# A change to a kernel

A Trainium2 kernel in raw Bass. Each change is traced through the code before it is run; then its result is given, and at the end why.

## The inputs

The reference program's inputs, by name, type and shape:

~~~text
x: float32 [128, 64, 256]
adj: float32 [64, 64]
L0_gnn_W1: float32 [512, 256]
L0_gnn_b1: float32 [512]
L0_gnn_g1: float32 [512]
L0_gnn_be1: float32 [512]
L0_gnn_W2: float32 [256, 512]
L0_gnn_b2: float32 [256]
L0_gnn_g2: float32 [256]
L0_gnn_be2: float32 [256]
L1_gnn_Wc: float32 [256, 256]
L1_gnn_bc: float32 [256]
L1_gnn_g1: float32 [256]
L1_gnn_be1: float32 [256]
L1_gnn_Wq: float32 [256, 256]
L1_gnn_Wk: float32 [256, 256]
L1_gnn_Wv: float32 [256, 256]
L1_gnn_Wo: float32 [256, 256]
L1_gnn_bo: float32 [256]
L1_gnn_g2: float32 [256]
L1_gnn_be2: float32 [256]
L1_gnn_W1: float32 [256, 512]
L1_gnn_b1: float32 [512]
L1_gnn_W2: float32 [512, 256]
L1_gnn_b2: float32 [256]
L1_gnn_g3: float32 [256]
L1_gnn_be3: float32 [256]
L2_gnn_Wg0: float32 [256, 256]
L2_gnn_bg0: float32 [256]
L2_gnn_Wg1: float32 [256, 256]
L2_gnn_bg1: float32 [256]
L2_gnn_Wih: float32 [4, 1024, 256]
L2_gnn_Whh: float32 [4, 1024, 256]
L2_gnn_bih: float32 [4, 1024]
L2_gnn_bhh: float32 [4, 1024]
L3_gnn_W: float32 [256, 256]
L3_gnn_a: float32 [512, 1]
~~~

## The kernel

This version passes the check below. Parts that the changes do not touch are left out, as marked.

~~~python
from contextlib import ExitStack
import concourse.bass as bass
from concourse import mybir
F32 = mybir.dt.float32
F16 = mybir.dt.float16
ALU = mybir.AluOpType
ACT = mybir.ActivationFunctionType
AX = mybir.AxisListType
P = 128
BATCH, NODES, DIM = 128, 64, 256
HID = 2 * DIM
HEADS = 4
HEAD_DIM = DIM // HEADS
GATES = 4 * DIM
SKIPS = 4
KT = DIM // P
HT = HID // P
TILE = 512
BLK = TILE // P
TILE_BATCHES = TILE // NODES
TILES = BATCH * NODES // TILE
STREAMS = 2
ROUNDS = TILES // STREAMS
BANKS = 4
EPS = 1e-5
WSCALE = 256.0
UNSCALE = 1.0 / WSCALE
SQUARES = 4
SQUARINGS = SQUARES * (ROUNDS - 1)
MASK_L1, MASK_OFF, MASK_L3 = 1.0e9, 2.0e9, 1.0e30
# ... lines 31 to 35 left out
UNIT = 1408
STAGES = 2
# ... lines 38 to 49 left out
ROWS = ["bc", "g1", "be1", "bo", "g2", "be2", "b2", "g3", "be3", "bg0", "bg1"]
# ... lines 51 to 57 left out
PARTS = 2
# ... lines 59 to 83 left out
def parts(n):
    steps = rounds(n)
    part = -(-len(steps) // PARTS)
# ... lines 87 to 92 left out
HALVES = 2
HALF = BLK // HALVES
HTOK = TILE // HALVES
GATE_I, GATE_F, GATE_G, GATE_O = range(4)
# ... lines 97 to 102 left out
    p, step, first = CELLS[c]
# ... lines 104 to 120 left out
def build(nc, x, adj, adj_t, wpack, w3t, cols, rows, out):
    ctx = ExitStack()
    with ctx:
        def sb(name, shape, dt=F32):
            return ctx.enter_context(nc.sbuf_tensor(name, shape, dt))
        def sem(name):
            return ctx.enter_context(nc.semaphore(name))
# ... lines 128 to 132 left out
        row = sb("row", [P, len(ROWS), DIM])
        ident = sb("ident", [P, P])
        a_bd = sb("a_bd", [P, P])
        at_bd = sb("at_bd", [P, P])
        gcn_t = sb("gcn_t", [P, P])
        cheb_t = sb("cheb_t", [P, P])
        mask1 = sb("mask1", [P, P])
        mask3 = sb("mask3", [P, P])
        lstm_b = sb("lstm_b", [P, SKIPS * GATES // P])
        wa1 = sb("wa1", [P, 2, KT], F16)
        wa2 = sb("wa2", [P, 2, KT, P], F16)
        bn1 = sb("bn1", [P, 2, HT])
        bn2 = sb("bn2", [P, 2, KT])
        small = sb("small", [P, 64])
        setup = sb("setup", [P, 32])
        act_in = [sb(f"act_in_{s}", [P, KT, TILE]) for s in range(STREAMS)]
        xa = [sb(f"xa_{s}", [P, BLK, DIM]) for s in range(STREAMS)]
        t = [sb(f"t_{s}", [P, BLK, DIM]) for s in range(STREAMS)]
        x1 = [sb(f"x1_{s}", [P, BLK, DIM]) for s in range(STREAMS)]
        xb = [sb(f"xb_{s}", [P, BLK, DIM]) for s in range(STREAMS)]
        hl_a = [sb(f"hl_a_{s}", [P, 2, KT, TILE], F16) for s in range(STREAMS)]
        hl_b = [sb(f"hl_b_{s}", [P, 2, KT, TILE], F16) for s in range(STREAMS)]
        pool_mem = [sb(f"pool_mem_{s}", [P, 5 * KT * TILE]) for s in range(STREAMS)]
# ... lines 156 to 162 left out
        sums = sb("sums", [P, HALF * P], F16)
        gbias = sb("gbias", [P, 2, DIM], F16)
        ones_row = sb("ones_row", [P, P], F16)
        abias = sb("abias", [P, 2, DIM], F16)
# ... lines 167 to 169 left out
        bnst1 = sb("bnst1", [P, HT, TILES, 6])
        bnst2 = sb("bnst2", [P, KT, TILES, 6])
        ps = [ctx.enter_context(nc.psum_tensor(f"ps_{s}", [P, BANKS, 512], F32)) for s in range(STREAMS)]
        h_dram = nc.dram_tensor("h_scratch", [TILES, P, HT, TILE], F32, kind="Internal").ap()
        o_dram = nc.dram_tensor("o_scratch", [TILES, P, KT, TILE], F32, kind="Internal").ap()
        x_tiles = x.rearrange("(r s b2 b) n d -> r s (b n) b2 d", r=ROUNDS, s=STREAMS, b=P // NODES)
        out_tiles = out.rearrange("(r s b2 b) n d -> r s (b n) b2 d", r=ROUNDS, s=STREAMS, b=P // NODES)
        h_tiles = h_dram.rearrange("(r s) p m n -> r s p m n", s=STREAMS)
        o_tiles = o_dram.rearrange("(r s) p m n -> r s p m n", s=STREAMS)
# ... lines 179 to 182 left out
        def vec(name, m):
            return col[:, C_AT[name][0] + m:C_AT[name][0] + m + 1]
        def vecs(name):
            a, n = C_AT[name]
            return col[:, a:a + n]
# ... lines 188 to 202 left out
        h_in = [sems(f"h_in_{i}") for i in range(2)]
        x3_in = sems("x3_in")
        used = []
        with ExitStack() as pctx:
            def psem(name):
                used.append(pctx.enter_context(nc.semaphore(name)))
                return used[-1]
            def psems(name):
                return [psem(f"{name}_{s}") for s in range(STREAMS)]
            zeroed = psem("zeroed")
            adj_in = psem("adj_in")
            vec_in = psem("vec_in")
            row_in = psem("row_in")
            w_in = [psem(f"w_in_{b}") for b in range(STAGES)]
            unit_hi = psem("unit_hi")
            unit_lo = psem("unit_lo")
# ... lines 219 to 230 stand in the diff
            hid = [pool_mem[s][:, 0:HT * TILE].rearrange("p (m n) -> p m n", m=HT) for s in range(STREAMS)]
            stage = [pool_mem[b][:, HT * TILE:HT * TILE + UNIT] for b in range(STAGES)]
            first_hid = [pool_mem[s][:, HT * TILE:2 * HT * TILE].rearrange("p (m n) -> p m n", m=HT)
                         for s in range(STREAMS)]
            w3t_sb = t[0]
            ones = x1[0][:, 0, 0:P]
            scaled = x1[0][:, 1, 0:P]
            sym = x1[0][0:NODES, 2, 0:NODES]
# ... lines 239 to 244 stand in the diff
            rsum, csum, diag, deg, dinv = (setup[:, 8 + j:9 + j] for j in range(5))
            lam_r, lam_c = setup[:, 13:14], setup[:, 14:15]
# ... lines 247 to 255 stand in the diff
            def _(sp):
                sp.wait_ge(zeroed, 2)
                for b in range(2):
# ... lines 259 to 301 stand in the diff
                nc.gpsimd.memset(at_bd[:, :], 0.0).then_inc(zeroed, 1)
                nc.gpsimd.memset(ident[:, :], 0.0).then_inc(ident_ok, 1)
                nc.gpsimd.memset(ones, 1.0).then_inc(ident_ok, 1)
                nc.gpsimd.memset(nhalf[:, :], -0.5).then_inc(ident_ok, 1)
                nc.gpsimd.memset(zero[:, :], 0.0).then_inc(ident_ok, 1)
                pool.wait_ge(ident_ok, 4)
                nc.gpsimd.memset(sums[:, :], 0.0)
                nc.gpsimd.memset(gbias[:, :, :], 0.0)
                nc.gpsimd.memset(abias[:, :, :], 0.0)
                nc.gpsimd.memset(ones_row[:, :], 1.0)
                nc.gpsimd.affine_select(out=ident[:, :], in_=ident[:, :], compare_op=ALU.not_equal, fill=1.0, base=0,
# ... lines 313 to 324 stand in the diff
                def unit_high(r, b):
                    act.wait_ge(w_in[b], r * 16 + 16)
                    nc.scalar.activation(w_hi[:, bass.ds(r * (STAGES * UNIT) + b * UNIT, UNIT)], stage[b], ACT.Copy,
                                         scale=WSCALE).then_inc(unit_hi, 1)
                def agg_high(s, n):
                    act.wait_ge(agg_ps[s], n)
                    nc.scalar.copy(hl_a[s][:, 0, :, :], by_feature(s, 0)).then_inc(agg_hi[s], 1)
                def hid_bias(s, n):
                    act.wait_ge(hid_stored[s], n * 16 - 15)
                    act.wait_ge(hid_stats[s], n)
                    for m in range(HT):
# ... lines 336 to 343 stand in the diff
                    for s in range(STREAMS):
                        unit_high(r + 1, s)
                        hid_bias(s, r + 1)
                for s in range(STREAMS):
                    agg_high(s, ROUNDS)
                for s in range(STREAMS):
                    hid_bias(s, ROUNDS)
            @block.tensor
            def _(pe):
                pe.wait_ge(step, 6)
# ... lines 354 to 371 stand in the diff
                    pe.wait_ge(hid_out[s], n * HT - HT + 1)
                    for f in range(KT):
                        for b in range(BLK):
                            mm = nc.tensor.matmul(ps[s][:, f, b * P:(b + 1) * P], xa[s][:, b, f * P:(f + 1) * P],
                                                  gcn_t[:, :], start=True, stop=True)
                    mm.then_inc(agg_ps[s], 1)
                def hidden(s, n, ms):
                    agg = hl_a[s]
                    for m in ms:
                        if m == 0:
                            pe.wait_ge(agg_lo[s], n)
                        if hid_bank[s][m] in hid_bank[s][:m]:
                            pe.wait_ge(hid_out[s], n * HT - HT + 2)
                        for k in range(KT):
                            mm = product(ps[s][:, hid_bank[s][m], :], weight("l0_w1", k, m * P, P),
                                         (agg[:, 0, k, :], agg[:, 1, k, :]), k == 0, k == KT - 1)
                        mm.then_inc(hid_ps[s], 1)
                pe.wait_ge(step, 7)
                with pe.Fori(0, ROUNDS - 1) as r:
# ... lines 391 to 411 stand in the diff
                    nc.vector.scalar_tensor_tensor(w_lo[:, part], stage[b], WSCALE, w_hi[:, part], ALU.mult,
                                                   ALU.subtract).then_inc(unit_lo, 1)
                dve.wait_ge(adj_in, 64)
                dve.wait_ge(ident_ok, 5)
                nc.vector.reduce_sum(rsum, a_bd[:, :], axis=AX.X).then_inc(step, 1)
                nc.vector.reduce_sum(csum, at_bd[:, :], axis=AX.X).then_inc(step, 1)
                nc.vector.tensor_tensor_reduce(junk_full, a_bd[:, :], ident[:, :], 1.0, 0.0, ALU.mult, ALU.add,
                                               diag).then_inc(step, 1)
                dve.wait_ge(step, 3)
                nc.vector.scalar_tensor_tensor(deg, rsum, 1.0, csum, ALU.add, ALU.add).then_inc(step, 1)
                dve.wait_ge(step, 4)
                nc.vector.tensor_tensor(deg, deg, diag, ALU.subtract).then_inc(step, 1)
                dve.wait_ge(pow_ok, 1)
                nc.vector.tensor_tensor(junk_full, a_bd[:, :], ident[:, :], ALU.add).then_inc(sq_ready, 1)
                dve.wait_ge(sq_ready, 1)
# ... lines 427 to 482 stand in the diff
                        .then_inc(agg_lo[s], 1)
                def hid_stat(s, r, ms):
                    for m in ms:
                        dve.wait_ge(hid_out[s], r * HT + m + 2)
                        st = nc.vector.bn_stats(bnst1[:, m, bass.ds(r * STREAMS + s, 1), :]
                                                .rearrange("p o c -> p (o c)"), hid[s][:, m, :])
                    if HT - 1 in ms:
                        st.then_inc(hid_stats[s], 1)
                with dve.Fori(0, ROUNDS - 1) as r:
# ... lines 492 to 565 stand in the diff
                for done in used:
                    sp.sem_clear(done)
                def store(s, n):
# ... lines 569 to 578 stand in the diff
                            sp.wait_ge(rel_lo[s], (r * 2 + i - 1) * HT)
                            sp.dma_start(hid[i][s], h_tiles[bass.ds(r * 2 + i, 1), s].rearrange("o p m n -> (o p) m n"))\
# ... lines 581 to 591 stand in the diff
                    act.wait_ge(h_in[i][s], r * 16 + 16)
                    nc.scalar.activation(hid[i][s][:, 0, :], hid[i][s][:, 0, :], ACT.Identity, bias=bn1[:, 1, 0:1],
                                         scale=bn1[:, 0, 0:1]).then_inc(aff_act[s], 1)
# ... lines 595 to 603 left out
                def out_bias(s, n):
                    act.wait_ge(o_ps[s], n + 1)
                    act.wait_ge(o_stored[s], n * 16 - 15)
                    act.wait_ge(o_stats[s], n)
                    for m in range(KT):
                        nc.scalar.activation(act_in[s][:, m, :], ps[s][:, m, :], ACT.Identity, bias=vec("b2", m),
                                             scale=UNSCALE).then_inc(o_out[s], 1)
                for s in range(STREAMS):
                    nc.scalar.activation(small[:, 40 + s:41 + s], ident[:, 0:1], ACT.Copy).then_inc(o_out[s], 1)
# ... lines 613 to 632 left out
                    high(s, ROUNDS // 2 - 1, 1)
                    out_bias(s, ROUNDS - 1)
                for s in range(STREAMS):
# ... lines 636 to 642 stand in the diff
            def _(dve):
                for s in range(STREAMS):
                    nc.vector.memset(small[:, 42 + s:43 + s], 0.0).then_inc(o_stats[s], 1)
                    nc.vector.memset(small[:, 44 + s:45 + s], 0.0).then_inc(o_stored[s], 1)
                    nc.vector.memset(small[:, 46 + s:47 + s], 0.0).then_inc(o_ps[s], 1)
                def affine(s, r, i):
                    dve.wait_ge(h_in[i][s], r * 16 + 16)
                    for m in range(1, HT):
                        nc.vector.tensor_scalar(hid[i][s][:, m, :], hid[i][s][:, m, :], bn1[:, 0, m:m + 1],
                                                bn1[:, 1, m:m + 1], ALU.mult, ALU.add).then_inc(aff_dve[s], 1)
# ... lines 653 to 658 left out
                def out_stat(s, r):
                    for m in range(KT):
                        dve.wait_ge(o_out[s], r * KT + m + 2)
                        st = nc.vector.bn_stats(bnst2[:, m, bass.ds(r * STREAMS + s, 1), :]
                                                .rearrange("p o c -> p (o c)"), act_in[s][:, m, :])
                    st.then_inc(o_stats[s], 1)
# ... lines 665 to 669 left out
                with dve.Fori(0, ROUNDS // 2 - 1) as r:
# ... lines 671 to 675 left out
                    out_stat(1, r * 2)
                    affine(1, r + 1, 0)
                    low(0, r + 1, 0)
                    out_stat(0, r * 2 + 1)
                    affine(0, r + 1, 1)
                    low(1, r + 1, 0)
                    out_stat(1, r * 2 + 1)
                affine(1, ROUNDS // 2 - 1, 1)
# ... lines 684 to 704 stand in the diff
                def second(s, n):
                    pe.wait_ge(o_out[s], n * KT - KT + 1)
                    for k in range(HT):
                        pe.wait_ge(rel_lo[s], n * HT - (HT - 1 - k))
                        half = hl[s][k // KT]
                        for m in range(KT):
                            mm = product(ps[s][:, m, :], weight("l0_w2", k, m * P, P),
                                         (half[:, 0, k % KT, :], half[:, 1, k % KT, :]), k == 0, k == HT - 1)
# ... lines 713 to 716 left out
        with ExitStack() as pctx:
            def psems(name):
                return [pctx.enter_context(nc.semaphore(f"{name}_{s}")) for s in range(STREAMS)]
            class Signal:
                def __init__(self, name, order, ahead=0):
                    self.order = order.split()
                    self.ahead = ahead
                    self.sems = [[pctx.enter_context(nc.semaphore(f"{name}_{h}_{s}")) for h in range(HALVES)]
# ... lines 725 to 727 left out
                def at(self, s, n, h, which):
                    each = len(self.order)
                    return self.sems[s][h], n * each + self.ahead * each - (each - 1 - self.order.index(which))
                def before(self, s, n, h, which):
                    each = len(self.order)
                    return self.sems[s][h], n * each - (each - 1 - self.order.index(which))
            x_in = x3_in
            o_in, out_stored, y_ok = psems("o_in"), psems("out_stored"), psems("y_ok")
# ... lines 736 to 805 left out
            part = [[m[:, h * 2560:(h + 1) * 2560] for h in range(HALVES)] for m in mem]
# ... lines 807 to 833 left out
            def step_of(name):
                base, _, h = name.partition(".")
                return base, int(h or 0)
# ... lines 837 to 869 stand in the diff
            def _(pe):
                def turn_back(s, n, h, src, bank, which):
                    for b in range(HALF):
                        at_b = (h * HALF + b) * P
                        for f in range(KT):
                            mm = nc.tensor.transpose(tok(s, bank)[:, b, f * P:(f + 1) * P], src[:, f, at_b:at_b + P],
                                                     ident[:, :])
# ... lines 877 to 1080 left out
                with pe.Fori(1, ROUNDS) as r:
                    for some in parts(r):
                        with pe.Fori(0, 1):
                            for name, s, n in some:
                                run(name, s, n)
                for name, s, n in closing():
                    run(name, s, n)
# ... lines 1088 to 1094 stand in the diff
                def ln_apply(s, n, h):
                    act.wait_ge(*ln_out.at(s, n, h, "l3.nmr"))
                    for b in range(h * HALF, (h + 1) * HALF):
                        op = nc.scalar.activation(xb[s][:, b, :], t[s][:, b, :], ACT.Identity, bias=nmr[s][:, b:b + 1],
                                                  scale=rstd[s][:, b:b + 1])
                    op.then_inc(gat_ok.of(s, h), 1)
                def high(s, n, h, which):
                    src = fea(s, FEAT_BANK[which][h])
                    act.wait_ge(*feat_ps.at(s, n, h, which))
# ... lines 1104 to 1251 left out
            @block.vector
            def _(dve):
                for s in range(STREAMS):
                    for h in range(HALVES):
# ... lines 1256 to 1261 stand in the diff
                    nc.vector.memset(hold[:, held[0]:held[0] + 1], 0.0)
                    held[0] += 1
                def ln(s, n, h, j, last):
                    last.then_inc(ln_step.of(s, h), 1)
                    dve.wait_ge(*ln_step.at(s, n, h, f"{j}.t"))
                    for b in range(h * HALF, (h + 1) * HALF):
                        op = nc.vector.bn_stats(stats[s][:, b, :], t[s][:, b, :])
# ... lines 1269 to 1299 left out
                def add_y(s, n, h):
                    dve.wait_ge(x_in[s], n * 16)
# ... lines 1302 to 1305 left out
                def low(s, n, h, which):
                    dve.wait_ge(*feat_hi.at(s, n, h, which))
# ... lines 1308 to 1524 left out
~~~

## The check

Each version is built for the chip and then run in the instruction-level simulator with its race detector on. The run must end, and the outputs must be finite and agree with the reference within bounds. A version can fail by a data race, a semaphore race, a deadlock, NaN or inf, wrong values, a read of memory that it has not written, or a refusal by the build. The simulator fills memory that was never written with NaN and refuses most reads of bytes that still belong to an earlier tile. The race detector takes semaphore waits and drains, with what follows from them, as order. Queue order serves between TensorE's matmuls and transposes, except in the row-tile case below; on another engine it does not order a compute instruction's write after an earlier compute instruction's read, whatever the distance. It also counts as data races, when nothing orders them, two engines on one PSUM bank and 32-partition quadrant, reads included; two matmuls from different row tiles of one tiling mode into one bank and quadrant; and two Pool instructions in which different Q7 cores both read or both write the same 16 partitions, the cores being counted from each operand's start partition. A wait on an engine's compute instruction covers its earlier compute instructions. Most reads of SBUF or PSUM bytes last written under another tensor's name are refused, padding included.

## Change 1, to the kernel above

~~~diff
--- before.py
+++ after.py
@@ -219,12 +219,13 @@
             ident_ok = psem("ident_ok")
             step = psem("step")
             rows_ok = psem("rows_ok")
+            inv_ok = psem("inv_ok")
+            begun = psem("square_begun")
+            set_ok = psem("set_ok")
             pow_ok = psem("pow_ok")
             gcn_ps = psem("gcn_ps")
             sq_ps = psem("sq_ps")
             sq_ready = psem("sq_ready")
-            lam_ps = psem("lam_ps")
-            wa_ps = psem("wa_ps")
             x_in, agg_ps, agg_hi, agg_lo, hid_ps, hid_out, hid_stats, hid_stored = (
                 psems(n) for n in ("p1_x_in", "agg_ps", "agg_hi", "agg_lo", "hid_ps", "hid_out", "hid_stats", "hid_stored"))
             bn_step, bn_pow = psem("bn1_step"), psem("bn1_pow")
@@ -239,6 +240,7 @@
             powr = x1[0][0:NODES, 3, 0:NODES]
             junk = x1[1][0:NODES, 0, 0:NODES]
             junk_full = x1[1][:, 1, 0:P]
+            scaled_row = xb[1][:, :, :]
             tr_part = setup[0:NODES, 0:1]
             inv_tr = setup[0:NODES, 1:2]
             lam_part = setup[0:NODES, 2:4]
@@ -247,9 +249,8 @@
             lam_v = setup[:, 16:18]
             wa_f = setup[:, 20:20 + 2 * KT]
             spare = ps[1][:, BANKS - 1, :]
-            SUMS = spare[:, 2 * P:3 * P]
-            SQ, TR, LAM, WA, GCN = (spare[0:NODES, 0:NODES], spare[:, 64:65], spare[:, 66:68], spare[:, 72:72 + 2 * KT],
-                                    spare[:, P:2 * P])
+            SQ, TR, LAM, WA = spare[0:NODES, 0:NODES], spare[:, 64:65], spare[:, 66:68], spare[:, 72:72 + 2 * KT]
+            GCN, SUMS = (ps[0][:, BANKS - 1, j * P:(j + 1) * P] for j in range(2))
             hid_bank = [[2, 3, 0, 1], [2, 0, 1, 2]]
             block = pctx.enter_context(nc.Block())
             @block.sync
@@ -259,43 +260,42 @@
                     d = slice(b * NODES, (b + 1) * NODES)
                     sp.dma_start(a_bd[d, d], adj).then_inc(adj_in, 16)
                     sp.dma_start(at_bd[d, d], adj_t).then_inc(adj_in, 16)
+                for s in range(STREAMS):
+                    sp.dma_start(xa[s][:, :, :], x_tiles[1, s]).then_inc(x_in[s], 16)
+                sp.dma_start(stage[0], wpack[:, 0:UNIT]).then_inc(w_in[0], 16)
                 sp.dma_start(col[:, :], cols).then_inc(vec_in, 16)
+                sp.dma_start(stage[1], wpack[:, UNIT:2 * UNIT]).then_inc(w_in[1], 16)
                 sp.dma_start(w3t_sb[:, 0:KT, :], w3t).then_inc(vec_in, 16)
-                sp.dma_start(stage[0], wpack[:, 0:UNIT]).then_inc(w_in[0], 16)
-                for s in range(STREAMS):
-                    sp.dma_start(xa[s][:, :, :], x_tiles[0, s]).then_inc(x_in[s], 16)
-                sp.dma_start(stage[1], wpack[:, UNIT:2 * UNIT]).then_inc(w_in[1], 16)
                 sp.dma_start(row[:, :, :], rows.partition_broadcast(P)).then_inc(row_in, 16)
                 def store(s, n):
                     sp.wait_ge(hid_out[s], n * HT + 1)
-                    sp.dma_start(h_tiles[bass.ds(n - 1, 1), s].rearrange("o p m n -> (o p) m n"), hid[s])\
+                    sp.dma_start(h_tiles[bass.ds(n, 1), s].rearrange("o p m n -> (o p) m n"), hid[s])\
                         .then_inc(hid_stored[s], 16)
                 def load_unit(r, b):
                     sp.wait_ge(unit_lo, r * STAGES + b - (STAGES - 1))
                     sp.dma_start(stage[b], wpack[:, bass.ds(r * (STAGES * UNIT) + b * UNIT, UNIT)]).then_inc(w_in[b], 16)
-                def load_x(s, r):
+                def load_x(s, r, tile):
                     sp.wait_ge(agg_ps[s], r)
-                    sp.dma_start(xa[s][:, :, :], x_tiles[bass.ds(r, 1), s].rearrange("o p b d -> (o p) b d"))\
+                    sp.dma_start(xa[s][:, :, :], x_tiles[bass.ds(tile, 1), s].rearrange("o p b d -> (o p) b d"))\
                         .then_inc(x_in[s], 16)
                 for b in range(STAGES):
                     load_unit(1, b)
                 with sp.Fori(1, ROUNDS - 1) as r:
                     for s in range(STREAMS):
-                        load_x(s, r)
+                        load_x(s, r, r + 1)
                     for s in range(STREAMS):
                         load_unit(r + 1, s)
                         store(s, r)
                 for s in range(STREAMS):
-                    load_x(s, ROUNDS - 1)
-                for n in (ROUNDS - 1, ROUNDS):
-                    for s in range(STREAMS):
-                        store(s, n)
+                    load_x(s, ROUNDS - 1, 0)
+                for s in range(STREAMS):
+                    store(s, ROUNDS - 1)
                 for s in range(STREAMS):
                     sp.wait_ge(unit_lo, UNITS)
                     sp.wait_ge(hid_stored[s], 17)
-                    sp.dma_start(first_hid[s], h_tiles[0, s]).then_inc(h_in[0][s], 16)
-                for s in range(STREAMS):
-                    sp.wait_ge(hid_stored[s], 16 * ROUNDS + 1)
+                    sp.dma_start(first_hid[s], h_tiles[1, s]).then_inc(h_in[1][s], 16)
+                for s in range(STREAMS):
+                    sp.wait_ge(hid_stored[s], 16 * (ROUNDS - 1) + 1)
             @block.gpsimd
             def _(pool):
                 nc.gpsimd.memset(a_bd[:, :], 0.0).then_inc(zeroed, 1)
@@ -313,12 +313,47 @@
                                         pattern=[[-1, P]], channel_multiplier=1).then_inc(ident_ok, 1)
                 pool.wait_ge(step, 5)
                 nc.gpsimd.tensor_tensor(dinv, deg, nhalf[:, 0:1], ALU.pow).then_inc(pow_ok, 1)
-                pool.wait_ge(bn_step, HT + 1)
+                pool.wait_ge(adj_in, 64)
+                nc.gpsimd.tensor_scalar(mask1[:, :], a_bd[:, :], 0.0, MASK_L1, ALU.is_le, ALU.mult).then_inc(set_ok, 1)
+                nc.gpsimd.tensor_scalar(mask3[:, :], a_bd[:, :], 0.0, MASK_L3, ALU.is_equal, ALU.mult).then_inc(set_ok, 1)
+                pool.wait_ge(set_ok, 2)
+                nc.gpsimd.memset(mask1[0:NODES, NODES:P], MASK_OFF).then_inc(set_ok, 1)
+                pool.wait_ge(set_ok, 3)
+                nc.gpsimd.memset(mask1[NODES:P, 0:NODES], MASK_OFF).then_inc(set_ok, 1)
+                pool.wait_ge(set_ok, 4)
+                pool.wait_ge(vec_in, 32)
+                nc.gpsimd.tensor_tensor(lstm_b[:, :], vecs("bih"), vecs("bhh"), ALU.add).then_inc(set_ok, 1)
+                pool.wait_ge(set_ok, 5)
+                for g in (GATE_I, GATE_F, GATE_O):
+                    part = lstm_b[:, :].rearrange("p (w g k) -> p w g k", g=4, k=KT)[:, :, g, :]
+                    half = nc.gpsimd.tensor_scalar(part, part, 0.5, None, ALU.mult)
+                half.then_inc(set_ok, 1)
+                pool.wait_ge(set_ok, 6)
+                pool.wait_ge(row_in, 16)
+                g0 = ROWS.index("bg0")
+                for j, name in enumerate(("bo", "b2")):
+                    nc.gpsimd.tensor_scalar(scaled_row[:, j, :], row[:, ROWS.index(name), :], WSCALE, None, ALU.mult)
+                nc.gpsimd.tensor_scalar(scaled_row[:, 2:4, :], row[:, g0:g0 + 2, :], WSCALE, None, ALU.mult).then_inc(set_ok, 1)
+                pool.wait_ge(set_ok, 7)
+                done = 7
+                for p in (0, 32, 64):
+                    one = slice(p, p + 1)
+                    if p < 64:
+                        nc.gpsimd.tensor_copy(abias[one, :, :], scaled_row[one, 0:2, :])
+                    nc.gpsimd.tensor_copy(gbias[one, :, :], scaled_row[one, 2:4, :]).then_inc(set_ok, 1)
+                    done += 1
+                    pool.wait_ge(set_ok, done)
+                one = slice(32, 33)
+                nc.gpsimd.tensor_tensor(abias[one, :, :], scaled_row[one, 0:2, :], abias[one, :, :], ALU.subtract)                    .then_inc(set_ok, 1)
+                pool.wait_ge(set_ok, done + 1)
+                one = slice(64, 65)
+                nc.gpsimd.tensor_tensor(gbias[one, :, :], scaled_row[one, 2:4, :], gbias[one, :, :], ALU.subtract)                    .then_inc(set_ok, 1)
+                pool.wait_ge(set_ok, done + 2)
+                pool.wait_ge(bn_step, 2 * HT + 1)
                 nc.gpsimd.tensor_tensor(small[:, 24:24 + HT], small[:, 16:16 + HT], nhalf[:, 0:HT], ALU.pow)\
                     .then_inc(bn_pow, 1)
             @block.scalar
             def _(act):
-                act.wait_ge(vec_in, 32)
                 act.wait_ge(ident_ok, 5)
                 for s in range(STREAMS):
                     nc.scalar.activation(small[:, 40 + s:41 + s], ident[:, 0:1], ACT.Copy).then_inc(hid_out[s], 1)
@@ -336,8 +371,15 @@
                         act.wait_ge(hid_ps[s], n * HT - (HT - 1 - m))
                         nc.scalar.activation(hid[s][:, m, :], ps[s][:, hid_bank[s][m], :], ACT.Identity,
                                              bias=vec("b1", m), scale=UNSCALE).then_inc(hid_out[s], 1)
-                for b in range(STAGES):
-                    unit_high(0, b)
+                unit_high(0, 0)
+                act.wait_ge(step, 7)
+                for j in range(HALF):
+                    part = slice(j * P, (j + 1) * P)
+                    nc.scalar.copy(sums[0:1, part], SUMS[0:1, :])
+                    nc.scalar.copy(sums[64:65, part], SUMS[64:65, :])
+                    nc.scalar.copy(sums[32:33, part], SUMS[32:33, :]).then_inc(rows_ok, 1)
+                unit_high(0, 1)
+                act.wait_ge(vec_in, 32)
                 with act.Fori(0, ROUNDS - 1) as r:
                     for s in range(STREAMS):
                         agg_high(s, r + 1)
@@ -354,18 +396,11 @@
                 pe.wait_ge(ident_ok, 5)
                 nc.tensor.transpose(GCN, scaled, ident[:, :])
                 nc.tensor.matmul(SUMS, ones, at_bd[:, :], start=True, stop=True).then_inc(gcn_ps, 1)
-                pe.wait_ge(vec_in, 32)
-                pe.wait_ge(unit_lo, 1)
-                for half in range(2):
-                    for kt in range(KT):
-                        for ot in range(KT):
-                            mm = nc.tensor.matmul(WA[:, half * KT + kt:half * KT + kt + 1],
-                                                  w3t_sb[:, ot, kt * P:(kt + 1) * P],
-                                                  vec("a", half * KT + ot), start=(ot == 0), stop=(ot == KT - 1))
-                mm.then_inc(wa_ps, 1)
-                def square(k):
-                    pe.wait_ge(sq_ready, k * 2 + 2)
-                    nc.tensor.matmul(TR, ones[0:NODES, :], tr_part, start=True, stop=True)
+                def square(j, which):
+                    pe.wait_ge(sq_ready, j * 3 + 2 + which)
+                    pe.sem_inc(begun, 1)
+                    if which == 0:
+                        nc.tensor.matmul(TR, ones[0:NODES, :], tr_part, start=True, stop=True)
                     nc.tensor.matmul(SQ, powr, powr, start=True, stop=True).then_inc(sq_ps, 1)
                 def aggregate(s, n):
                     pe.wait_ge(x_in[s], n * 16)
@@ -391,21 +426,28 @@
                     for s in range(STREAMS):
                         aggregate(s, r + 1)
                     for s in range(STREAMS):
-                        square(r * SQUARES + 2 * s)
                         hidden(s, r + 1, range(HT // 2))
-                        square(r * SQUARES + 2 * s + 1)
+                        square(r * STREAMS + s, 0)
                         hidden(s, r + 1, range(HT // 2, HT))
+                        square(r * STREAMS + s, 1)
                 for s in range(STREAMS):
                     aggregate(s, ROUNDS)
                 hidden(0, ROUNDS, range(HT))
-                pe.wait_ge(sq_ready, 2 * SQUARINGS + 3)
-                nc.tensor.matmul(LAM, ones[0:NODES, :], lam_part, start=True, stop=True).then_inc(lam_ps, 1)
+                pe.wait_ge(vec_in, 32)
+                pe.wait_ge(sq_ready, 3 * (SQUARINGS // 2) + 3)
+                nc.tensor.matmul(LAM, ones[0:NODES, :], lam_part, start=True, stop=True)
+                for half in range(2):
+                    for kt in range(KT):
+                        for ot in range(KT):
+                            nc.tensor.matmul(WA[:, half * KT + kt:half * KT + kt + 1], w3t_sb[:, ot, kt * P:(kt + 1) * P],
+                                             vec("a", half * KT + ot), start=(ot == 0), stop=(ot == KT - 1))
                 hidden(1, ROUNDS, range(HT))
             @block.vector
             def _(dve):
                 for s in range(STREAMS):
                     nc.vector.memset(small[:, 42 + s:43 + s], 0.0).then_inc(hid_stats[s], 1)
                     nc.vector.memset(small[:, 44 + s:45 + s], 0.0).then_inc(hid_stored[s], 1)
+                    nc.vector.memset(small[:, 46 + s:47 + s], 0.0).then_inc(h_in[0][s], 16)
                 def unit_low(r, b):
                     part = bass.ds(r * (STAGES * UNIT) + b * UNIT, UNIT)
                     dve.wait_ge(unit_hi, r * STAGES + b + 1)
@@ -427,56 +469,31 @@
                 nc.vector.tensor_scalar(scaled, junk_full, dinv, None, ALU.mult).then_inc(step, 1)
                 dve.wait_ge(gcn_ps, 1)
                 nc.vector.tensor_scalar(gcn_t[:, :], GCN, dinv, None, ALU.mult).then_inc(step, 1)
+                unit_low(0, 0)
+                nc.vector.tensor_tensor(sym, a_bd[0:NODES, 0:NODES], at_bd[0:NODES, 0:NODES], ALU.add).then_inc(step, 1)
+                dve.wait_ge(step, 8)
+                nc.vector.tensor_scalar(sym, sym, 0.5, None, ALU.mult).then_inc(step, 1)
+                dve.wait_ge(step, 9)
+                nc.vector.tensor_copy(powr, sym).then_inc(step, 1)
+                dve.wait_ge(step, 10)
+                nc.vector.tensor_tensor_reduce(junk, powr, powr, 1.0, 0.0, ALU.mult, ALU.add, tr_part)\
+                    .then_inc(sq_ready, 1)
+                dve.wait_ge(rows_ok, HALF)
                 for j in range(HALF):
                     part = slice(j * P, (j + 1) * P)
-                    nc.vector.tensor_copy(sums[0:1, part], SUMS[0:1, :])
-                    nc.vector.tensor_copy(sums[64:65, part], SUMS[64:65, :])
-                    nc.vector.tensor_copy(sums[32:33, part], SUMS[32:33, :]).then_inc(rows_ok, 1)
-                for j in range(HALF):
-                    part = slice(j * P, (j + 1) * P)
-                    dve.wait_ge(rows_ok, j + 1)
-                    nc.vector.tensor_tensor(sums[32:33, part], SUMS[32:33, :], sums[32:33, part], ALU.subtract)\
-                        .then_inc(rows_ok, 1)
-                for b in range(STAGES):
-                    unit_low(0, b)
-                nc.vector.tensor_scalar(mask1[:, :], a_bd[:, :], 0.0, MASK_L1, ALU.is_le, ALU.mult).then_inc(step, 1)
-                nc.vector.tensor_scalar(mask3[:, :], a_bd[:, :], 0.0, MASK_L3, ALU.is_equal, ALU.mult).then_inc(step, 1)
-                dve.wait_ge(step, 9)
-                nc.vector.memset(mask1[0:NODES, NODES:P], MASK_OFF).then_inc(step, 1)
-                nc.vector.memset(mask1[NODES:P, 0:NODES], MASK_OFF).then_inc(step, 1)
-                dve.wait_ge(vec_in, 32)
-                nc.vector.tensor_tensor(lstm_b[:, :], vecs("bih"), vecs("bhh"), ALU.add).then_inc(step, 1)
-                dve.wait_ge(step, 12)
-                for g in (GATE_I, GATE_F, GATE_O):
-                    part = lstm_b[:, :].rearrange("p (w g k) -> p w g k", g=4, k=KT)[:, :, g, :]
-                    half = nc.vector.tensor_scalar(part, part, 0.5, None, ALU.mult)
-                half.then_inc(step, 1)
-                dve.wait_ge(wa_ps, 1)
-                nc.vector.tensor_scalar(wa_f, WA, WSCALE, None, ALU.mult).then_inc(step, 1)
-                dve.wait_ge(step, 14)
-                nc.vector.tensor_copy(wa1[:, 0, :], wa_f[:, 0:KT]).then_inc(step, 1)
-                nc.vector.tensor_copy(wa2[:, 0, :, :], wa_f[:, KT:2 * KT].unsqueeze(2).broadcast_to([P, KT, P]))\
-                    .then_inc(step, 1)
-                dve.wait_ge(step, 16)
-                nc.vector.tensor_tensor(wa1[:, 1, :], wa_f[:, 0:KT], wa1[:, 0, :], ALU.subtract).then_inc(step, 1)
-                nc.vector.tensor_tensor(wa2[:, 1, :, :], wa_f[:, KT:2 * KT].unsqueeze(2).broadcast_to([P, KT, P]),
-                                        wa2[:, 0, :, :], ALU.subtract).then_inc(step, 1)
-                nc.vector.tensor_tensor(sym, a_bd[0:NODES, 0:NODES], at_bd[0:NODES, 0:NODES], ALU.add).then_inc(step, 1)
-                dve.wait_ge(step, 19)
-                nc.vector.tensor_scalar(sym, sym, 0.5, None, ALU.mult).then_inc(step, 1)
-                dve.wait_ge(step, 20)
-                nc.vector.tensor_copy(powr, sym).then_inc(step, 1)
-                dve.wait_ge(step, 21)
-                nc.vector.tensor_tensor_reduce(junk, powr, powr, 1.0, 0.0, ALU.mult, ALU.add, tr_part)\
-                    .then_inc(sq_ready, 1)
-                def square(k):
-                    dve.wait_ge(sq_ps, k + 1)
-                    nc.vector.reciprocal(inv_tr, TR[0:NODES, :]).then_inc(step, 1)
-                    dve.wait_ge(step, k + 22)
-                    nc.vector.tensor_scalar(powr, SQ, inv_tr, None, ALU.mult).then_inc(sq_ready, 1)
-                    dve.wait_ge(sq_ready, k * 2 + 3)
-                    nc.vector.tensor_tensor_reduce(junk, powr, powr, 1.0, 0.0, ALU.mult, ALU.add, tr_part)\
-                        .then_inc(sq_ready, 1)
+                    nc.vector.tensor_tensor(sums[32:33, part], SUMS[32:33, :], sums[32:33, part], ALU.subtract)
+                unit_low(0, 1)
+                def square(j, which):
+                    dve.wait_ge(sq_ps, j * 2 + which + 1)
+                    if which == 0:
+                        nc.vector.reciprocal(inv_tr, TR[0:NODES, :]).then_inc(inv_ok, 1)
+                        dve.wait_ge(inv_ok, j + 1)
+                        nc.vector.tensor_scalar(powr, SQ, inv_tr, None, ALU.mult).then_inc(sq_ready, 1)
+                    else:
+                        nc.vector.tensor_copy(powr, SQ).then_inc(sq_ready, 1)
+                        dve.wait_ge(sq_ready, j * 3 + 4)
+                        nc.vector.tensor_tensor_reduce(junk, powr, powr, 1.0, 0.0, ALU.mult, ALU.add, tr_part)\
+                            .then_inc(sq_ready, 1)
                 def agg_low(s, n):
                     dve.wait_ge(agg_hi[s], n)
                     nc.vector.tensor_tensor(hl_a[s][:, 1, :, :], by_feature(s, 0), hl_a[s][:, 0, :, :], ALU.subtract)\
@@ -492,74 +509,45 @@
                     for s in range(STREAMS):
                         agg_low(s, r + 1)
                     for s in range(STREAMS):
-                        square(r * SQUARES + 2 * s)
                         unit_low(r + 1, s)
                         hid_stat(s, r, range(HT // 2))
-                        square(r * SQUARES + 2 * s + 1)
+                        square(r * STREAMS + s, 0)
                         hid_stat(s, r, range(HT // 2, HT))
+                        square(r * STREAMS + s, 1)
                 for s in range(STREAMS):
                     agg_low(s, ROUNDS)
-                dve.wait_ge(row_in, 16)
-                g0 = ROWS.index("bg0")
-                for p in (0, 32, 64):
-                    one = slice(p, p + 1)
-                    nc.vector.tensor_scalar(gbias[one, :, :], row[one, g0:g0 + 2, :], WSCALE, None, ALU.mult)\
-                        .then_inc(rows_ok, 1)
-                dve.wait_ge(rows_ok, HALVES * HALF + 3)
-                for j, name in enumerate(("bo", "b2")):
-                    nc.vector.tensor_scalar(abias[0:1, j, :], row[0:1, ROWS.index(name), :], WSCALE, None, ALU.mult)
-                    nc.vector.tensor_scalar(abias[32:33, j, :], row[32:33, ROWS.index(name), :], WSCALE, None, ALU.mult)\
-                        .then_inc(rows_ok, 1)
-                one = slice(32, 33)
-                for j, name in enumerate(("bo", "b2")):
-                    dve.wait_ge(rows_ok, HALVES * HALF + 4 + j)
-                    nc.vector.scalar_tensor_tensor(abias[one, j, :], row[one, ROWS.index(name), :], WSCALE, abias[one, j, :],
-                                                   ALU.mult, ALU.subtract).then_inc(rows_ok, 1)
-                one = slice(64, 65)
-                nc.vector.scalar_tensor_tensor(gbias[one, :, :], row[one, g0:g0 + 2, :], WSCALE, gbias[one, :, :], ALU.mult,
-                                               ALU.subtract).then_inc(rows_ok, 1)
-                dve.wait_ge(sq_ready, 2 * SQUARINGS + 2)
+                dve.wait_ge(sq_ready, 3 * (SQUARINGS // 2) + 2)
                 nc.vector.tensor_tensor_reduce(junk, sym, powr, 1.0, 0.0, ALU.mult, ALU.add, lam_part[:, 0:1])\
                     .then_inc(pow_ok, 1)
                 dve.wait_ge(pow_ok, 2)
                 nc.vector.tensor_tensor_reduce(junk, ident[0:NODES, 0:NODES], powr, 1.0, 0.0, ALU.mult, ALU.add,
                                                lam_part[:, 1:2]).then_inc(sq_ready, 1)
                 hid_stat(0, ROUNDS - 1, range(HT))
-                dve.wait_ge(lam_ps, 1)
-                nc.vector.tensor_copy(lam_v, LAM).then_inc(pow_ok, 1)
-                dve.wait_ge(pow_ok, 3)
-                nc.vector.reciprocal(lam_r, lam_v[:, 1:2]).then_inc(pow_ok, 1)
-                dve.wait_ge(pow_ok, 4)
-                nc.vector.tensor_scalar(lam_c, lam_v[:, 0:1], lam_r, 1e-8, ALU.mult, ALU.add).then_inc(pow_ok, 1)
-                dve.wait_ge(pow_ok, 5)
-                nc.vector.reciprocal(lam_r, lam_c).then_inc(pow_ok, 1)
-                dve.wait_ge(pow_ok, 6)
-                nc.vector.tensor_scalar(lam_c, lam_r, 2.0, None, ALU.mult).then_inc(pow_ok, 1)
-                dve.wait_ge(pow_ok, 7)
-                nc.vector.scalar_tensor_tensor(cheb_t[:, :], at_bd[:, :], lam_c, ident[:, :], ALU.mult, ALU.subtract)\
-                    .then_inc(pow_ok, 1)
-                hid_stat(1, ROUNDS - 1, range(HT))
-                for s in range(STREAMS):
-                    dve.wait_ge(hid_stats[s], ROUNDS + 1)
+                dve.wait_ge(hid_stats[0], ROUNDS + 1)
+                dve.wait_ge(hid_stats[1], ROUNDS)
                 for m in range(HT):
+                    dve.wait_ge(hid_out[1], (ROUNDS - 1) * HT + m + 2)
+                    nc.vector.bn_stats(bnst1[:, m, TILES - 1, :], hid[1][:, m, :]).then_inc(bn_step, 1)
+                    dve.wait_ge(bn_step, 2 * m + 1)
                     nc.vector.bn_aggr(small[:, 2 * m:2 * m + 2], bnst1[:, m, :, :].rearrange("p t c -> p (t c)"))\
                         .then_inc(bn_step, 1)
                 m_v = small[:, 0:2 * HT].rearrange("p (m c) -> p m c", c=2)
-                dve.wait_ge(bn_step, HT)
+                dve.wait_ge(bn_step, 2 * HT)
                 nc.vector.tensor_scalar(small[:, 16:16 + HT], m_v[:, :, 1], EPS, None, ALU.add).then_inc(bn_step, 1)
                 dve.wait_ge(bn_pow, 1)
                 nc.vector.tensor_tensor(bn1[:, 0, :], vecs("g1"), small[:, 24:24 + HT], ALU.mult).then_inc(bn_step, 1)
-                dve.wait_ge(bn_step, HT + 2)
+                dve.wait_ge(bn_step, 2 * HT + 2)
                 nc.vector.tensor_tensor(small[:, 32:32 + HT], m_v[:, :, 0], bn1[:, 0, :], ALU.mult).then_inc(bn_step, 1)
-                dve.wait_ge(bn_step, HT + 3)
+                dve.wait_ge(bn_step, 2 * HT + 3)
                 nc.vector.tensor_tensor(bn1[:, 1, :], vecs("be1"), small[:, 32:32 + HT], ALU.subtract).then_inc(bn_step, 1)
         with ExitStack() as pctx:
             aff_act, aff_dve, rel_hi, rel_lo, o_ps, o_out, o_stats, o_stored = (
                 sems(n) for n in ("aff_act", "aff_dve", "rel_hi", "rel_lo", "o_ps", "o_out", "o_stats", "o_stored"))
-            hid = [first_hid, [pool_mem[s][:, 0:HT * TILE].rearrange("p (m n) -> p m n", m=HT) for s in range(STREAMS)]]
+            hid = [hid, first_hid]
             hl = [[hl_a[s], hl_b[s]] for s in range(STREAMS)]
             bn_step = sem("bn2_step")
             bn_pow = sem("bn2_pow")
+            set2_ok = sem("set2_ok")
             block = pctx.enter_context(nc.Block())
             @block.sync
             def _(sp):
@@ -569,10 +557,6 @@
                     sp.wait_ge(o_out[s], n * KT + 1)
                     sp.dma_start(o_tiles[bass.ds(n - 1, 1), s].rearrange("o p m n -> (o p) m n"), act_in[s][:, :, :])\
                         .then_inc(o_stored[s], 16)
-                for s in range(STREAMS):
-                    sp.dma_start(hid[1][s], h_tiles[1, s]).then_inc(h_in[1][s], 16)
-                for s in range(STREAMS):
-                    sp.dma_start(xa[s][:, :, :], x_tiles[0, s]).then_inc(x3_in[s], 16)
                 with sp.Fori(1, ROUNDS // 2) as r:
                     for i in range(2):
                         for s in range(STREAMS):
@@ -581,11 +565,12 @@
                                 .then_inc(h_in[i][s], 16)
                         for s in range(STREAMS):
                             store(s, r * 2 + i - 1)
-                for i in range(2):
-                    for s in range(STREAMS):
-                        store(s, ROUNDS - 1 + i)
-                for s in range(STREAMS):
-                    sp.wait_ge(o_stored[s], 16 * ROUNDS + 1)
+                for s in range(STREAMS):
+                    sp.dma_start(xa[s][:, :, :], x_tiles[ROUNDS - 1, s]).then_inc(x3_in[s], 16)
+                for s in range(STREAMS):
+                    store(s, ROUNDS - 1)
+                for s in range(STREAMS):
+                    sp.wait_ge(o_stored[s], 16 * (ROUNDS - 1) + 1)
             @block.scalar
             def _(act):
                 def affine(s, r, i):
@@ -636,7 +621,7 @@
                     out_bias(s, ROUNDS)
             @block.gpsimd
             def _(pool):
-                pool.wait_ge(bn_step, KT + 1)
+                pool.wait_ge(bn_step, 2 * KT + 1)
                 nc.gpsimd.tensor_tensor(small[:, 24:24 + KT], small[:, 16:16 + KT], nhalf[:, 0:KT], ALU.pow)\
                     .then_inc(bn_pow, 1)
             @block.vector
@@ -684,21 +669,41 @@
                 for s in range(STREAMS):
                     low(s, ROUNDS // 2 - 1, 1)
                     out_stat(s, ROUNDS - 2)
-                for s in range(STREAMS):
-                    out_stat(s, ROUNDS - 1)
-                for s in range(STREAMS):
-                    dve.wait_ge(o_stats[s], ROUNDS + 1)
+                out_stat(0, ROUNDS - 1)
+                nc.vector.tensor_copy(lam_v, LAM).then_inc(set2_ok, 1)
+                nc.vector.tensor_scalar(wa_f, WA, WSCALE, None, ALU.mult).then_inc(set2_ok, 1)
+                dve.wait_ge(set2_ok, 2)
+                nc.vector.reciprocal(lam_r, lam_v[:, 1:2]).then_inc(set2_ok, 1)
+                nc.vector.tensor_copy(wa1[:, 0, :], wa_f[:, 0:KT])
+                nc.vector.tensor_copy(wa2[:, 0, :, :], wa_f[:, KT:2 * KT].unsqueeze(2).broadcast_to([P, KT, P]))\
+                    .then_inc(set2_ok, 1)
+                dve.wait_ge(set2_ok, 4)
+                nc.vector.tensor_scalar(lam_c, lam_v[:, 0:1], lam_r, 1e-8, ALU.mult, ALU.add).then_inc(set2_ok, 1)
+                nc.vector.tensor_tensor(wa1[:, 1, :], wa_f[:, 0:KT], wa1[:, 0, :], ALU.subtract)
+                nc.vector.tensor_tensor(wa2[:, 1, :, :], wa_f[:, KT:2 * KT].unsqueeze(2).broadcast_to([P, KT, P]),
+                                        wa2[:, 0, :, :], ALU.subtract)
+                dve.wait_ge(set2_ok, 5)
+                nc.vector.reciprocal(lam_r, lam_c).then_inc(set2_ok, 1)
+                dve.wait_ge(set2_ok, 6)
+                nc.vector.tensor_scalar(lam_c, lam_r, 2.0, None, ALU.mult).then_inc(set2_ok, 1)
+                dve.wait_ge(set2_ok, 7)
+                nc.vector.scalar_tensor_tensor(cheb_t[:, :], at_bd[:, :], lam_c, ident[:, :], ALU.mult, ALU.subtract)
+                dve.wait_ge(o_stats[0], ROUNDS + 1)
+                dve.wait_ge(o_stats[1], ROUNDS)
                 for m in range(KT):
+                    dve.wait_ge(o_out[1], (ROUNDS - 1) * KT + m + 2)
+                    nc.vector.bn_stats(bnst2[:, m, TILES - 1, :], act_in[1][:, m, :]).then_inc(bn_step, 1)
+                    dve.wait_ge(bn_step, 2 * m + 1)
                     nc.vector.bn_aggr(small[:, 2 * m:2 * m + 2], bnst2[:, m, :, :].rearrange("p t c -> p (t c)"))\
                         .then_inc(bn_step, 1)
                 m_v = small[:, 0:2 * KT].rearrange("p (m c) -> p m c", c=2)
-                dve.wait_ge(bn_step, KT)
+                dve.wait_ge(bn_step, 2 * KT)
                 nc.vector.tensor_scalar(small[:, 16:16 + KT], m_v[:, :, 1], EPS, None, ALU.add).then_inc(bn_step, 1)
                 dve.wait_ge(bn_pow, 1)
                 nc.vector.tensor_tensor(bn2[:, 0, :], vecs("g2"), small[:, 24:24 + KT], ALU.mult).then_inc(bn_step, 1)
-                dve.wait_ge(bn_step, KT + 2)
+                dve.wait_ge(bn_step, 2 * KT + 2)
                 nc.vector.tensor_tensor(small[:, 32:32 + KT], m_v[:, :, 0], bn2[:, 0, :], ALU.mult).then_inc(bn_step, 1)
-                dve.wait_ge(bn_step, KT + 3)
+                dve.wait_ge(bn_step, 2 * KT + 3)
                 nc.vector.tensor_tensor(bn2[:, 1, :], vecs("be2"), small[:, 32:32 + KT], ALU.subtract).then_inc(bn_step, 1)
             @block.tensor
             def _(pe):
@@ -837,33 +842,35 @@
             block = pctx.enter_context(nc.Block())
             @block.sync
             def _(sp):
-                def load_o(s, r):
-                    sp.dma_start(act_in[s][:, :, :], o_tiles[bass.ds(r, 1), s].rearrange("o p m n -> (o p) m n"))\
+                def load_o(s, tile):
+                    sp.dma_start(act_in[s][:, :, :], o_tiles[bass.ds(tile, 1), s].rearrange("o p m n -> (o p) m n"))\
                         .then_inc(o_in[s], 16)
-                def load_x(s, r):
-                    sp.dma_start(xa[s][:, :, :], x_tiles[bass.ds(r, 1), s].rearrange("o p b d -> (o p) b d"))\
+                def load_x(s, tile):
+                    sp.dma_start(xa[s][:, :, :], x_tiles[bass.ds(tile, 1), s].rearrange("o p b d -> (o p) b d"))\
                         .then_inc(x_in[s], 16)
-                def store(s, n):
+                def store(s, n, tile):
                     for h in range(HALVES):
                         sp.wait_ge(*gat_ok.at(s, n, h, "out"))
-                    sp.dma_start(out_tiles[bass.ds(n - 1, 1), s].rearrange("o p b d -> (o p) b d"), xb[s][:, :, :])\
+                    sp.dma_start(out_tiles[bass.ds(tile, 1), s].rearrange("o p b d -> (o p) b d"), xb[s][:, :, :])\
                         .then_inc(out_stored[s], 16)
                 def load_next(s, n):
                     for h in range(HALVES):
                         sp.wait_ge(*tok_ps.at(s, n, h, "y"))
-                    load_o(s, n)
+                    load_o(s, n - 1)
                     for h in range(HALVES):
                         sp.wait_ge(*ln_step.at(s, n, h, "l1.t"))
-                    load_x(s, n)
-                for s in range(STREAMS):
-                    load_o(s, 0)
-                with sp.Fori(1, ROUNDS) as n:
+                    load_x(s, n - 1)
+                for s in range(STREAMS):
+                    load_next(s, 1)
+                for s in range(STREAMS):
+                    store(s, 1, ROUNDS - 1)
+                with sp.Fori(2, ROUNDS) as n:
                     for s in range(STREAMS):
                         load_next(s, n)
                     for s in range(STREAMS):
-                        store(s, n)
-                for s in range(STREAMS):
-                    store(s, ROUNDS)
+                        store(s, n, n - 2)
+                for s in range(STREAMS):
+                    store(s, ROUNDS, ROUNDS - 2)
                 for s in range(STREAMS):
                     sp.wait_ge(out_stored[s], 16 * ROUNDS + 1)
             @block.tensor
@@ -1088,7 +1095,7 @@
             @block.scalar
             def _(act):
                 def norm_y(s, n):
-                    act.wait_ge(o_in[s], n * 16)
+                    act.wait_ge(o_in[s], n * 16 - 15)
                     for m in range(KT):
                         nc.scalar.activation(act_in[s][:, m, :], act_in[s][:, m, :], ACT.Identity,
                                              bias=bn2[:, 1, m:m + 1], scale=bn2[:, 0, m:m + 1]).then_inc(y_ok[s], 1)
@@ -1256,6 +1263,7 @@
                         nc.vector.memset(small[:, 40 + 2 * s + h:41 + 2 * s + h], 0.0).then_inc(banks_free.of(s, h), 1)
                         nc.vector.memset(small[:, 48 + 2 * s + h:49 + 2 * s + h], 0.0).then_inc(gat_ok.of(s, h), len(gat_ok.order))
                     nc.vector.memset(small[:, 44 + s:45 + s], 0.0).then_inc(out_stored[s], 1)
+                    nc.vector.memset(small[:, 52 + s:53 + s], 0.0).then_inc(o_in[s], 1)
                 held = [0]
                 def wait_apart(semaphore, value):
                     dve.wait_ge(semaphore, value)
~~~

### Trace

1. Hunks in order (ROUNDS = 8, HT = 4, KT = 2, HALF = 2, SQUARINGS = 28).
- Semaphores: adds `inv_ok`, `begun`, `set_ok`; drops `lam_ps`, `wa_ps`.
- `scaled_row` aliases `xb[1]`.
- `GCN`, `SUMS` move from `ps[1]` bank 3 to `ps[0]` bank 3.
- SP, phase 1: loads reordered; x tiles 1..7, then 0; the last `h` store is dropped; `first_hid` gets tile 1 on `h_in[1]`.
- Pool: takes over masks, `lstm_b`, `abias`, `gbias` under `set_ok`; `bn_step` wait 9.
- ACT: `vec_in` wait moves later; ACT copies `SUMS` into `sums`.
- PE: `square(j, which)`, `pe.sem_inc(begun, 1)`; WA matmuls move next to LAM.
- DVE, phase 1: `h_in[0]` seeded by 16; new `step`, `sq_ready`, `bn_step` counts; the LAM reader leaves.
- Phase 2: `hid = [hid, first_hid]`; `x3_in` load moves; last `o` store dropped; LAM, WA read under `set2_ok`.
- Phase 3: tile 7 first; `o_in` seeded by 1, wait `n * 16 - 15`.

2. `ps[0]` bank 3, early readers. PE writes `GCN`, `SUMS` and increments `gcn_ps`. DVE waits `gcn_ps >= 1`, reads `GCN`, raising `step` to 7 (three reductions, two `deg` ops, `scaled`, `gcn_t`). ACT waits `step >= 7` before the `SUMS` copies, so it follows both PE and that DVE read. DVE waits `rows_ok >= 2`, the last ACT copy, before the subtracts. ACT and DVE do not meet on the bank.

3. `ps[0]` bank 3, next writer. `hid_bank[0] = [2, 3, 0, 1]`, so `hidden(0, 1)` with m = 1 writes bank 3. Does it follow the DVE subtracts? At m = 0 PE waits `agg_lo[0] >= 1`, incremented by DVE's `agg_low(0, 1)`, which stands after the subtracts in DVE's program. A wait on an engine's compute instruction covers its earlier compute instructions, and the subtracts followed `rows_ok`. Closed by `pe.wait_ge(agg_lo[s], n)`.

4. Squaring counts. Seeds bring `sq_ready` to 1 (`junk_full` add) and 2 (first `tr_part`). PE `square(0,0)` waits 2; DVE waits `sq_ps` 1, reciprocal, `inv_ok` 1, writes `powr`: 3. PE `square(0,1)` waits 3; DVE waits `sq_ps` 2, copies: 4, waits 4, reduces: 5. PE `square(1,0)` waits 5. Middle j = 6: PE waits 20, 21; the value after j = 5 is 2 + 18 = 20. Last j = 13 ends at 44 = `3 * 14 + 2`; `lam_part` gives 45, PE's wait. Each PE write of `TR`/`SQ` follows the DVE increment that covers the prior reads. The power is still squared 28 times, normalised every second time; entries stay bounded since the trace scaling keeps the Frobenius norm at most 1. `begun` is only incremented, never waited on, and cleared in the next block.

5. Progress in the reordered loop. PE `square(0,1)` needs DVE `square(0,0)`, behind `unit_low(1,0)` and `hid_stat(0,0,[0,1])`. ACT `unit_high(1,0)` needs `load_unit(1,0)`, which waits `unit_lo >= 1`; `hid_bias(0,1)` m = 0,1 needs `hid_ps` 1, 2. The `hid_ps` increments precede it on PE, and `unit_low(0,0)` precedes the loop on DVE, so no cycle forms. `unit_low(0,0)` waits `unit_hi` 1, which ACT raises before its `step` wait.

6. `LAM`, `WA` in `ps[1]` bank 3. PE writes them after `sq_ready >= 45` and `vec_in >= 32`; DVE has no later read of that bank in phase 1. `start=True` clears written-bits, not data, per the Trainium skill, PSUM — Partial Sum Buffer, and each WA group of two finishes before the next opens. `second` writes banks 0 and 1 only, so the values survive to the phase 2 reads. The block boundary orders them; the PE lines 685 to 704 outside the hunks are not printed.

7. `vec_in` on ACT. `col` is first read by `vec("b1", m)` in `hid_bias`, inside the loop, after `act.wait_ge(vec_in, 32)`. DVE's `vecs("g1")` read follows `hid_out`, which carries that wait.

8. Tile indices and `h_in`. Round n stores to `h_tiles[n]`, n = 1..7; round 8 holds tile 0 in `hid`. `hid_stored` ends at 1 + 112 = 113, SP's wait. `first_hid` covers `stage` bytes, guarded by `unit_lo >= UNITS`, and tile 1 is stored by value 17. `h_in[0]` starts at 16 from the DVE memset and `h_in[1]` at 16 from the DMA; phase 2 loads r = 1..3 follow `rel_lo`, which follows the waiters at 16. In phase 3 `o_in` is 1, 17, ..., 113 for n = 1..8, matching `n * 16 - 15`; `act_in` and `xa` hold tile 7 at n = 1, stored to 7; n = 2 holds tile 0, stored to `n - 2`; n = 8 goes to 6. Consistent.

9. `bn_step`. For m = 0: stats 1, wait 1, aggr 2; m = 3: stats 7, wait 7, aggr 8; EPS add 9, Pool's wait. `hid_stats[0] >= 9` covers every earlier `bn_stats`. Phase 2 with KT = 2 gives 4 and 5 alike. `set2_ok`: 2, then 3 and 4 with wait 4, then 5, 6, 7; each read follows its wait.

10. Pool masks. The check counts cores from each operand's start partition, and the Trainium skill, GPSIMD Engine Reference, warns that consecutive Pool instructions are no barrier between cores. The two mask ops read `a_bd` 0:128 with the same core map; `adj_in` follows `zeroed`. `mask1[64:128]` starts at 64, so other cores write it, but `set_ok >= 3` precedes it. The `lstm_b` halvings share one map and disjoint columns.

11. Pool bias rows. `scaled_row` rows 0..3 are written under `xb_1` before `set_ok` 7. Each p ends with an increment and wait (8, 9, 10); within one p both copies use the same core. Reads of `scaled_row` at 32 and 64 by core 0 are separated by waits; the subtracts by 11 and 12. Both SBUF inputs of each subtract start on one partition. The early memsets of `gbias`, `abias` are covered by `pool.wait_ge(step, 5)`, since DVE raised `step` after `ident_ok >= 5` from the later `affine_select`. `sums` is covered for ACT by its own `ident_ok` wait. No Pool operand lies in PSUM.

12. Removed waits. DVE's `row_in` wait moved to Pool; `wa_ps` and `lam_ps` are replaced by the block boundary. The fp16 high and low parts still sum to the scaled value; with WSCALE a power of two the fp32 staging is exact. The Trainium skill does not say whether the build limits Pool `is_le`, `is_equal` or fp16 outputs; these are two-operation and mixed-dtype forms on plain SBUF operands.

13. Weighing. No step reached a failure. The remaining exposure is a build refusal of a Pool form, then an unordered Pool pair. The riskiest new access is PE's m = 1 write into `ps[0]` bank 3 against the `SUMS` readers, closed by `pe.wait_ge(agg_lo[s], n)`. The forecast is a pass.

Verdict before the run: it passes the check (chance of passing: 62 in 100).

### Result

The version passed the check. It also gave the right result on a Trainium2 chip.

## Why change 1 passed

A near version failed with a data race:

~~~text
PsumBankConflict: PSUM bank conflict (core 0): DVE READ(ps_0) and the earlier Activation READ(ps_0) both use PSUM bank 3, partitions 32-63, and nothing orders them: the earlier instruction is Activation instruction #9 and engine DVE is only synchronized with Activation instructions through #6.
Prior Instruction I-202 : ACT TensorCopy out=[dt.float16@sums_set+8320:[[256, 1], [1, 128]]] in=[dt.float32@ps_0_set+67200:[[2048, 1], [1, 128]]]  update:S[rows_ok]++1
[cut]
~~~

From that version to this one:

~~~diff
--- before.py
+++ after.py
@@ -339,5 +339,6 @@
                 for p in (0, 32, 64):
                     one = slice(p, p + 1)
-                    nc.gpsimd.tensor_copy(abias[one, :, :], scaled_row[one, 0:2, :]) if p < 64 else None
+                    if p < 64:
+                        nc.gpsimd.tensor_copy(abias[one, :, :], scaled_row[one, 0:2, :])
                     nc.gpsimd.tensor_copy(gbias[one, :, :], scaled_row[one, 2:4, :]).then_inc(set_ok, 1)
                     done += 1
@@ -478,7 +479,7 @@
                 nc.vector.tensor_tensor_reduce(junk, powr, powr, 1.0, 0.0, ALU.mult, ALU.add, tr_part)\
                     .then_inc(sq_ready, 1)
+                dve.wait_ge(rows_ok, HALF)
                 for j in range(HALF):
                     part = slice(j * P, (j + 1) * P)
-                    dve.wait_ge(rows_ok, j + 1)
                     nc.vector.tensor_tensor(sums[32:33, part], SUMS[32:33, :], sums[32:33, part], ALU.subtract)
                 unit_low(0, 1)
~~~

The most exposed place is `ps[0]` bank 3, which after the change has two reading engines: ACT copies `SUMS` into `sums`, and DVE reads `SUMS[32:33, :]` for the subtract. The check counts two engines on one bank and quadrant as a race, reads included. The Trainium skill, PSUM — Partial Sum Buffer, agrees: ScalarE and VectorE reads of one bank and quadrant collide on the chip.

ACT increments `rows_ok` once per j, on its `SUMS[32:33, :]` copy, so the count ends at HALF = 2. `dve.wait_ge(rows_ok, HALF)` holds both subtracts until all six copies are done.

The near version waited `rows_ok >= j + 1` inside the loop. At j = 0 that covers only the first three copies, so the subtract could overlap the j = 1 copy. The message matches: bank 3, partitions 32-63, and I-202 carries `update:S[rows_ok]++1`. DVE was synchronized through #6 and the copy is #9, three ACT instructions later, one trip of j. The DVE instruction is cut from the message; it is likely the j = 0 subtract. In the original kernel, copies and subtracts all ran on DVE, so `j + 1` had only to order the `sums` read after its write.

The trace in hindsight. Step 2 decided it: "DVE waits `rows_ok >= 2`, the last ACT copy, before the subtracts" names the line whose weaker form failed in the near version. One aside is false: step 6 says that the PE lines 685 to 704 are not printed, but lines 684 to 704 stand in the diff and are DVE lines up to `@block.tensor`; the PE lines left out after `second` are 713 to 716. The result settles the doubt of steps 12 and 13: the build accepts this kernel's Pool `is_le`, `is_equal` and fp16 output forms, and the chip run gave the right result. Step 6 rested on the unprinted PE lines of phase 2 leaving `ps[1]` bank 3 alone; step 8 rested on unprinted `rel_lo` and `gat_ok` lines; step 5 took the increments of `unit_hi` and `hid_ps` only through the first trip.

To carry over. When a change moves some readers of a PSUM bank to another engine, check that the remaining engine's wait covers each of the other engine's accesses to that bank and quadrant that does not itself follow the remaining engine's read, not only the copy whose output it consumes. A per-trip wait kept from the one-engine version lets the next trip's read overlap.
